# Two residual, layer-normalised graph layers: edge attention, then graph convolution

A Trainium2 kernel in raw Bass, and a series of changes to it. Each change is traced through the code, then its result is given.

The kernel is raw engine code: five engine streams run over 11 blocks of up to 128 rows, and semaphores alone order them. The sync queue loads the adjacency, features and weights. ACT takes the high half of each split operand and DVE the low remainder, so that PE can multiply in two or three passes. PE sums neighbours for the first layer, then accumulates 12 units of `mix` through four PSUM banks in the order of `MIX_ORDER`, with the edge-attention matmuls placed between slices of that list. Pool builds constants and looks up candidate edges by indirect DMA. At the end `weigh` and `correct` form each output block in one of six banks (the last block also takes `tr[0]`), ACT and DVE normalise it in a `y4` slot, and the block is stored.

## The inputs

The reference program's inputs, by name, type and shape:

~~~text
x: float32 [1354, 512]
adj: float32 [1354, 1354]
L0_gnn_rel_pair_index: int32 [10000, 2]
L0_gnn_Wq: float32 [512, 512]
L0_gnn_bq: float32 [512]
L0_gnn_Wk: float32 [512, 512]
L0_gnn_bk: float32 [512]
L1_gnn_weight: float32 [512, 512]
L1_gnn_bias: float32 [512]
~~~

## The kernel

This version passes the check below. Parts that the changes do not touch are left out, as marked.

~~~python
import numpy as np
import concourse.bass as bass
from concourse import mybir
from contextlib import ExitStack
N = 1354
H = 512
E = 10000
HEADS = 8
DK = H // HEADS
P = 128
T = (N + P - 1) // P
LAST = N - (T - 1) * P
NP = T * P
KF = H // P
EP = P
EC = -(-E // EP)
SLOTS = 64
TOP = 8
LOOKED = 47
LEFT = EC - LOOKED
EB = 4
LOOKS = (LEFT + EB - 1) // EB
HOT_PARTS = 3
FIRST_PARTS = ((0, 3), (3, 6), (6, 9), (9, T))
WORDS_BEFORE = {2: (2,), 3: (3,), 4: (4,), 5: (5, 6), 6: (7, 8), 7: (9, 10)}
CASTS_AFTER = {0: (4,), 1: (5,), 2: (6,), 3: (7, 8), 4: (9,), 5: (10,)}
LOOKS_IN = {8: (0, 1, 2, 3), 9: (4, 5, 6, 7)}
LOOK_AT = (0, 3, 6, 9)
MIX_ORDER = [(u, k) for u in range(2) for k in range(T - 1)] + [(u, T - 1) for u in range(2)] + [(u, k) for u in range(2, 12) for k in range(T)]
OUT_ORDER = (*range(5), T - 1, *range(5, T - 1))
BIAS_ROW = SLOTS - 1
SPANS = [(0, 512), (512, 1024), (1024, N)]
UNITS = KF * len(SPANS)
HALF = H // 2
LAST_PARTS = ((0, 320), (320, H))
OUTS = 6
EARLY = 4
RING = 3
YS = 4
GW = H + 2
XS = 64.0
WS = 256.0
WQS = 16.0
TINY = float(np.float32(1e-7))
A0 = float(np.float32(np.exp(-1e-7)))
EPS = 1e-5
FAR = 4096.0
GONE = -1e30
def resnorm_graph(nc, x, adj, pairs, pairs_left, b_qk, w1, b1, adj_t, adj_cols, wq_t, wk_t, adj_diag, out):
    f32, f16, i32 = mybir.dt.float32, mybir.dt.float16, mybir.dt.int32
    i16, u8 = mybir.dt.int16, mybir.dt.uint8
    ALU, ACT, AX = mybir.AluOpType, mybir.ActivationFunctionType, mybir.AxisListType
    width = [P] * (T - 1) + [LAST]
    with ExitStack() as ctx:
        def sb(name, shape, dt=f32):
            return ctx.enter_context(nc.sbuf_tensor(name, shape, dt))
        def sem(name):
            return ctx.enter_context(nc.semaphore(name))
        row_dram = nc.dram_tensor("row_dram", [LEFT * EP], f16, kind="Internal").ap()
        col_dram = nc.dram_tensor("col_dram", [LEFT * EP], u8, kind="Internal").ap()
        sums_dram = nc.dram_tensor("sums_dram", [NP, GW], f32, kind="Internal").ap()
        live_map = nc.dram_tensor("live_map", [N, N], f32, kind="Internal").ap()
# ... lines 63 to 145 left out
        def take(n):
            nonlocal at
            at += n
            return raw[:, at - n:at]
        EXTRA = SLOTS + 3
# ... lines 151 to 173 left out
        tr = [ctx.enter_context(nc.psum_tensor(f"tr{i}", [P, 512], f32)) for i in range(3)]
        tr16 = [b[:, :].bitcast(f16) for b in tr]
        acc = [ctx.enter_context(nc.psum_tensor(f"acc{i}", [P, 512], f32)) for i in range(5)]
        WORD, PRE, TOT, MANY, CMP = 0, EC, EC + TOP, EC + 2 * TOP, EC + 2 * TOP + 4
# ... lines 178 to 211 left out
        def rows(ap2d, t):
            return ap2d[t * P:t * P + width[t], :]
        KEYS = 1
        KEY_TURNS = 5
        ROWS = KEYS + T * KEY_TURNS
        HEAD_TURNS = 4
        TAIL = 5 + HEADS * HEAD_TURNS
        ROW_TURNS = TAIL + 9
        HALVES = ROWS + T * ROW_TURNS
        MIX = HALVES + 1
        MIX_TURNS = 2
        FINISHED = MIX + KF * MIX_TURNS
        ROW_STEPS = 8 + HEADS * 11 + 3 + 3
        def overflow(eng):
            eng.wait_ge(count_ready, 1)
            return eng.If(eng.value_load(count_i[0:1, 0:1], min_val=0, max_val=E) > SLOTS)
# ... lines 228 to 241 left out
        def general_pool(pool):
            pool.wait_ge(map_idx_ready, 1)
            pool.wait_ge(map_zeroed, 16 * T)
            for c in range(EC):
                nc.gpsimd.indirect_dma_start(
                    out=live_flat, out_offset=bass.IndirectOffsetOnAxis(ap=ed_idx[0:EP, c:c + 1], axis=0),
                    in_=ones[0:EP, 0:1], in_offset=None, bounds_check=N * N - 1, oob_is_err=False).then_inc(map_marked, 16)
                pool.wait_ge(map_marked, 16 * (c + 1))
            pool.wait_ge(turn, FINISHED)
# ... lines 251 to 301 left out
        def general_act(act):
            A = nc.scalar
# ... lines 304 to 333 left out
        def general_dve(dve):
            V = nc.vector
# ... lines 336 to 338 left out
            def step(ins):
                nonlocal k
                k += 1
                ins.then_inc(general_step, 1)
                dve.wait_ge(general_step, base + k)
# ... lines 344 to 431 left out
        def out_bank(t):
            return (acc[3], tr[1], acc[2], acc[4], acc[0], acc[1])[t % OUTS]
        def last_bank(half):
            return (out_bank(T - 1), tr[0])[half]
        def sum_bank(i):
            return (acc[0], acc[1], tr[2])[i % 3]
        def mix_bank(u):
            return acc[(2, 4, 0, 1)[u % 4]]
        def y4(t):
            return (y if t % 4 < 2 else xd)[:, t % 2, :]
        def edge_slice(n):
            return slice(n * EB * EP, min((n + 1) * EB, LEFT) * EP)
        @block.sync
        def _(sp):
            sp.dma_start(ed_i[:], pairs.rearrange("(p c) two -> p c two", p=EP)).then_inc(edges_loaded, 16)
            for g, (a, b) in enumerate(FIRST_PARTS):
                sp.dma_start(stage[:, 0:2, a * P:b * P],
                             adj_t[0:2].rearrange("t p c -> p t c")[:, :, a * P:b * P]).then_inc(first_loaded[g], 16)
                if g < 3:
                    sp.dma_start(x_sb[:, a:b, :], x[a * P:b * P, :].rearrange("(t p) h -> p t h", p=P)).then_inc(x_loaded[g], 16)
            sp.dma_start(x_sb[:, T - 2, :], rows(x, T - 2)).then_inc(x_loaded[3], 16)
            sp.dma_start(x_sb[0:64, T - 1, :], x[(T - 1) * P:(T - 1) * P + 64, :]).then_inc(x_loaded[3], 16)
            sp.wait_ge(pad_zeroed, 1)
            sp.dma_start(x_sb[64:LAST, T - 1, :], x[(T - 1) * P + 64:N, :]).then_inc(x_loaded[3], 16)
            def load_adj(t):
                if t >= RING + 2:
                    sp.wait_ge(adj_cast, t - RING - 1)
                elif t >= RING:
                    sp.wait_ge(first_cast, len(FIRST_PARTS))
                sp.dma_start(stage[:, t % RING, :], adj_t[t]).then_inc(adj_loaded[t % RING], 16)
            load_adj(2)
            sp.wait_ge(edges_split, 2)
            sp.dma_start(row_dram.rearrange("(c p) -> c p", c=LEFT), row16[:]).then_inc(row_stored, 16)
            sp.dma_start(col_dram.rearrange("(c p) -> c p", c=LEFT), col8[:]).then_inc(col_stored, 16)
            load_adj(3)
            load_adj(4)
            load_adj(5)
            load_adj(6)
            sp.wait_ge(row_stored, 16)
            sp.dma_start(hot[:, :], row_dram.partition_broadcast(P)).then_inc(row_spread, 16)
            load_adj(7)
            sp.wait_ge(col_stored, 16)
            sp.dma_start(cols[:, :], col_dram.partition_broadcast(P)).then_inc(col_spread, 16)
            for t in range(8, T):
                load_adj(t)
            sp.dma_start(bias_row[:, :], b1.rearrange("(o h) -> o h", o=1)).then_inc(bias_row_loaded, 16)
            sp.dma_start(bias_col[:, :, :], b_qk).then_inc(bias_loaded, 16)
            sp.wait_ge(adj_cast, T - 2)
            sp.dma_start(w1_raw, w1.rearrange("(k p) o -> p k o", p=P)).then_inc(w1_loaded, 16)
            sp.dma_start(wT[:, 0], wq_t.rearrange("(k p) o -> p k o", p=P)).then_inc(wq_loaded, 16)
            sp.dma_start(wT[:, 1], wk_t.rearrange("(k p) o -> p k o", p=P)).then_inc(wk_loaded, 16)
            sp.wait_ge(bias_split, 2)
            sp.dma_start(stackR[BIAS_ROW:BIAS_ROW + 1, :, :], bias_hl[:, :, :]).then_inc(biased, 16)
            with overflow(sp):
                general_sp(sp)
            for n, t in enumerate(OUT_ORDER[:-1]):
                sp.wait_ge(z_normed, n + 1)
                sp.dma_start(rows(out, t), y4(n)[0:width[t]]).then_inc(out_stored[n % 4], 16)
            sp.wait_ge(z_normed, T)
            sp.wait_ge(z_half_normed, 1)
            sp.dma_start(rows(out, OUT_ORDER[-1])[0:64, :], y4(T - 1)[0:64, :]).then_inc(last_stored[0], 16)
            for b in range(4):
                sp.wait_ge(out_stored[b], 16 * len(range(b, T - 1, 4)))
            for half in range(2):
                sp.wait_ge(last_stored[half], 16)
        @block.gpsimd
        def _(pool):
            nc.gpsimd.memset(x_sb[64:P, T - 1, :], 0.0).then_inc(pad_zeroed, 1)
            pool.wait_ge(pad_zeroed, 1)
            nc.gpsimd.memset(eps[:], EPS).then_inc(consts, 1)
            nc.gpsimd.memset(ones16[:], 1.0).then_inc(pool_step, 1)
            nc.gpsimd.memset(ones[:], 1.0).then_inc(pool_step, 1)
            nc.gpsimd.memset(ident[:], 0.0).then_inc(pool_step, 1)
            pool.wait_ge(pool_step, 3)
            nc.gpsimd.affine_select(out=ident16[:], in_=ones16[:], compare_op=ALU.is_equal, fill=0.0,
                                    base=0, pattern=[[-1, P]], channel_multiplier=1).then_inc(consts, 1)
            for k in range(T):
                nc.gpsimd.memset(power[:, k:k + 1], float(2 ** k)).then_inc(consts, 1)
            nc.gpsimd.memset(bit_eye[:, :, P:P + 1], 1.0).then_inc(consts, 1)
            nc.gpsimd.iota(row_no[:], pattern=[[P, T]], base=0, channel_multiplier=1,
                           allow_small_or_imprecise_dtypes=True).then_inc(consts, 1)
            nc.gpsimd.affine_select(out=ident[:], in_=ident[:], compare_op=ALU.not_equal, fill=1.0,
                                    base=0, pattern=[[-1, P]], channel_multiplier=1).then_inc(slot_consts, 1)
            nc.gpsimd.affine_select(out=below16[:], in_=ones16[:], compare_op=ALU.is_gt, fill=0.0,
                                    base=0, pattern=[[1, P]], channel_multiplier=-1).then_inc(slot_consts, 1)
            nc.gpsimd.iota(slot_of[:].rearrange("p (a b) -> p a b", a=2), pattern=[[0, 2], [1, SLOTS]], base=0, channel_multiplier=0,
                           allow_small_or_imprecise_dtypes=True).then_inc(slot_consts, 1)
            nc.gpsimd.memset(earlier[:], 1.0).then_inc(late_consts, 1)
            for half in range(2):
# ... lines 521 to 528 left out
            for c in range(LOOKED):
                nc.gpsimd.indirect_dma_start(
                    out=ed_adj[0:EP, c:c + 1], out_offset=None, in_=adj_flat,
                    in_offset=bass.IndirectOffsetOnAxis(ap=ed_idx[0:EP, c:c + 1], axis=0)).then_inc(edges_looked_up, 16)
            pool.wait_ge(edges_looked_up, 16 * LOOKED)
            nc.gpsimd.memset(stackL[0:64, :], 1.0).then_inc(ones_laid, 1)
            pool.wait_ge(top_ready, 1)
            for c in range(TOP):
                nc.gpsimd.indirect_dma_start(
                    out=found[0:EP, c:c + 1], out_offset=None, in_=adj_flat,
                    in_offset=bass.IndirectOffsetOnAxis(ap=top_i[0:EP, 3, c:c + 1], axis=0)).then_inc(top_found, 16)
            pool.wait_ge(slot_idx_ready, 1)
            nc.gpsimd.indirect_dma_start(
# ... lines 542 to 564 left out
        def _(act):
            def cast_adj(t):
                act.wait_ge(adj_loaded[t % RING], 16 * (t // RING + (t % RING == 2)))
                nc.scalar.copy(adjT[:, :, t * P:(t + 1) * P],
                               stage[:, t % RING, :].rearrange("p (k i) -> p k i", k=T)).then_inc(adj_cast, 1)
            def cast_first(g):
                a, b = FIRST_PARTS[g]
                act.wait_ge(first_loaded[g], 16)
                nc.scalar.copy(adjT[:, a:b, 0:2 * P].rearrange("p k (t i) -> p t k i", t=2),
                               stage[:, 0:2, a * P:b * P].rearrange("p t (k i) -> p t k i", i=P)).then_inc(first_cast, 1)
            def root(s, floor):
                return nc.scalar.activation(s[:, 10:11], s[:, 7:8], ACT.Sqrt, bias=floor)
            def high_x(g):
                act.wait_ge(x_loaded[g], 16 if g < 3 else 48)
                for t in range(*FIRST_PARTS[g]):
                    nc.scalar.mul(xs[:, 0, t, :], x_sb[:, t, :], XS).then_inc(x_hi, 1)
# ... lines 581 to 585 left out
            for k in range(T):
                nc.scalar.mul(bit_eye[:, k, 0:P], ident16[:], float(2 ** k)).then_inc(bit_eye_ready, 1)
            for g in range(len(FIRST_PARTS)):
                cast_first(g)
# ... lines 590 to 592 left out
            for i in range(T):
                act.wait_ge(moments_ready, i + 1)
                act.wait_ge(coefs_ready, i + 1)
                root(st[:, i % 2], eps_row[:, i:i + 1]).then_inc(root_ready, 1)
                act.dma_start(sums_dram[i * P:(i + 1) * P, 0:H], y4(i)).then_inc(y_stored[i % YS], 16)
                for t in CASTS_AFTER.get(i, ()):
                    cast_adj(t)
# ... lines 600 to 606 left out
            def mix_high(u):
                i, j = SPANS[u // KF]
                act.wait_ge(mix_done, u + 1)
                nc.scalar.mul(mix[:, 0, u % KF, i:j], mix_bank(u)[:, 0:j - i], 1.0 / XS).then_inc(mix_hi, 1)
# ... lines 611 to 617 left out
            act.wait_ge(bias_row_loaded, 16)
            nc.scalar.mul(bias_hl[:, 0], bias_row[:, :], WS).then_inc(bias_split, 1)
            for u in range(3):
                mix_high(u)
            act.wait_ge(w1_loaded, 16)
            nc.scalar.mul(whl[:, 0], w1_raw, WS).then_inc(w1_hi, 1)
            for u in range(3, 5):
                mix_high(u)
# ... lines 626 to 651 left out
            act.wait_ge(change_ready, 1)
            nc.scalar.mul(stackR[64:P, 0, :], dx1[64:P, :], WS).then_inc(right_hi, 1)
            act.wait_ge(dS_done, 1)
            nc.scalar.mul(stackR[0:BIAS_ROW, 0, :], tr[2][0:BIAS_ROW, :], 1.0 / XS).then_inc(right_hi, 1)
            mix_high(11)
            with overflow(act):
                general_act(act)
            for t in range(T):
                act.wait_ge(z_moments, t + 1)
                root(st[:, t % 2], eps[:]).then_inc(z_root, 1)
                act.wait_ge(z_stats, t + 1)
                part = y4(t) if t < T - 1 else y4(t)[:, 0:HALF]
                nc.scalar.activation(part, part, ACT.Identity, bias=st[:, t % 2, 9:10],
                                     scale=st[:, t % 2, 8:9]).then_inc(z_normed, 1)
            act.wait_ge(z_normed, T)
            act.wait_ge(z_half_normed, 1)
            act.dma_start(rows(out, OUT_ORDER[-1])[64:P, :], y4(T - 1)[64:P, :]).then_inc(last_stored[1], 16)
        @block.vector
        def _(dve):
            steps = 0
            def step(ins):
                nonlocal steps
                steps += 1
                ins.then_inc(dve_step, 1)
                dve.wait_ge(dve_step, steps)
            V = nc.vector
            dve.wait_ge(edges_loaded, 16)
            e_i, e, o2, eok = ed_i[0:EP], ed[0:EP], ok2[0:EP], ed_ok[0:EP]
            step(V.tensor_copy(e, e_i))
            step(V.tensor_scalar(o2, e, 0.0, float(N), ALU.is_lt, ALU.mult))
            step(V.tensor_tensor(e, e, o2, ALU.add))
            step(V.tensor_scalar(o2, e, float(N), None, ALU.is_lt))
# ... lines 684 to 689 left out
            def edge_keys():
                step(V.tensor_tensor(eok, e[:, :, 0], e[:, :, 1], ALU.not_equal))
                step(V.tensor_tensor(eok, eok, ein, ALU.mult))
                step(V.scalar_tensor_tensor(ed_key[0:EP], e[:, :, 0], 2048.0, e[:, :, 1], ALU.mult, ALU.add))
                step(V.scalar_tensor_tensor(ed_key[0:EP], ed_key[0:EP], 1.0, eok, ALU.add, ALU.mult))
            def split_left():
                dve.wait_ge(left_loaded, 16)
                step(V.tensor_copy(left, left_i))
                step(V.tensor_scalar(left_n.bitcast(f32), left, 0.0, float(N), ALU.is_lt, ALU.mult))
                step(V.tensor_tensor(left, left, left_n.bitcast(f32), ALU.add))
                step(V.tensor_copy(left_n, left))
                step(V.tensor_scalar(left_n, left_n, P - 1, None, ALU.bitwise_and))
                V.tensor_copy(row16[:], left_n[:, :, 0]).then_inc(edges_split, 1)
                V.tensor_copy(col8[:], left_n[:, :, 1]).then_inc(edges_split, 1)
            def edge_bits():
                whole, block_no = ed_n[0:EP, LOOKED:EC], ed_block[0:EP, LOOKED:EC]
                step(V.tensor_copy(whole, e[:, LOOKED:EC, 1]))
                step(V.tensor_scalar(block_no, whole, 7, 15, ALU.logical_shift_right, ALU.bitwise_and))
                step(V.tensor_scalar(block_no, block_no, 127, 1 << 23, ALU.add, ALU.mult))
                step(V.tensor_copy(ed_bit[0:EP, LOOKED:EC], block_no.bitcast(f32)))
            def split_x(t):
                dve.wait_ge(x_hi, t + 1)
                V.scalar_tensor_tensor(xs[:, 1, t, :], x_sb[:, t, :], XS, xs[:, 0, t, :],
                                       ALU.mult, ALU.subtract).then_inc(x_lo, 1)
            def fold(i):
                bank, new = tr[i % 2], fold_in[:, i % 2, :]
                dve.wait_ge(words_done, i + 1)
                V.tensor_copy(counts[:, i, 0:1], bank[:, P:P + 1]).then_inc(dve_step, 1)
                (V.scalar_tensor_tensor(folded[:] if i == 0 else new, ident16[:], diag_bit[:, i:i + 1], bank[:, 0:P], ALU.mult, ALU.add)
                 ).then_inc(words_folded, 1)
                if i:
                    dve.wait_ge(words_folded, i + 1)
                    V.tensor_tensor(folded[:], folded[:], new, ALU.bitwise_or).then_inc(dve_step, 1)
                nonlocal steps
                steps += 2 if i else 1
            def coefs(ts):
                dve.wait_ge(dve_step, steps)
                col = slice(ts[0], ts[-1] + 1)
                step(V.scalar_tensor_tensor(gain[:, col], counts[:, col, 0], XS, two_c0[:, col], ALU.mult, ALU.add))
                step(V.reciprocal(gain[:, col], gain[:, col]))
                step(V.tensor_tensor(inv[:, col], gain[:, col], neg_c0[:, col], ALU.mult))
                step(V.tensor_scalar(inv[:, col], inv[:, col], 1.0, None, ALU.add))
                V.scalar_tensor_tensor(eps_row[:, col], inv[:, col], EPS, inv[:, col], ALU.mult, ALU.mult).then_inc(coefs_ready, len(ts))
            def moments(s, v):
                step(V.bn_stats(s[:, 0:6], v))
                return V.bn_aggr(s[:, 6:8], s[:, 0:6])
            def scale_shift(s):
                step(V.reciprocal(s[:, 8:9], s[:, 10:11]))
                return V.tensor_scalar(s[:, 9:10], s[:, 6:7], -1.0, s[:, 8:9], ALU.mult, ALU.mult)
            def hot_part(n):
                a, b = LEFT * EP * n // HOT_PARTS, LEFT * EP * (n + 1) // HOT_PARTS
                dve.wait_ge(row_spread, 16)
                V.tensor_scalar(hot[:, a:b], hot[:, a:b], row_no[:, 0:1], None, ALU.is_equal).then_inc(hot_ready, 1)
            def pick(n):
                dve.wait_ge(looked, n + 1)
                dve.wait_ge(col_spread, 16)
                part, bank = edge_slice(n), tr[n % 2]
                V.scalar_tensor_tensor(hot[:, part], cols[:, part], row_no[:, 0:1], bank[:, 0:part.stop - part.start],
                                       ALU.is_equal, ALU.mult).then_inc(picked, 1)
            def mix_low(u):
                i, j = SPANS[u // KF]
                dve.wait_ge(mix_hi, u + 1)
                V.scalar_tensor_tensor(mix[:, 1, u % KF, i:j], mix_bank(u)[:, 0:j - i], 1.0 / XS, mix[:, 0, u % KF, i:j],
                                       ALU.mult, ALU.subtract).then_inc(mix_lo, 1)
            fits = slot[:, 8:9]
            dve.wait_ge(consts, 4 + T)
# ... lines 756 to 768 left out
            def add_sums(i):
                dve.wait_ge(sums_done, i + 1)
                dve.wait_ge(coefs_ready, i + 1)
                if i >= YS:
                    dve.wait_ge(x1_ready, i - YS + 1)
                    dve.wait_ge(y_stored[i % YS], 16 * (i // YS))
                V.scalar_tensor_tensor(y4(i), sum_bank(i)[:, :], gain[:, i:i + 1], x_sb[:, i, :],
                                       ALU.mult, ALU.add).then_inc(y_ready, 1)
                dve.wait_ge(y_ready, i + 1)
                if i >= 2:
                    dve.wait_ge(x1_ready, i - 1)
                moments(st[:, i % 2], y4(i)).then_inc(moments_ready, 1)
            def scale_shift_of(i):
                dve.wait_ge(root_ready, i + 1)
                scale_shift(st[:, i % 2]).then_inc(stats_ready, 1)
            def low_x1(i):
                dve.wait_ge(x1_hi, i + 1)
                V.scalar_tensor_tensor(x1s[:, 1, i, :], x_sb[:, i, :], XS, x1s[:, 0, i, :],
                                       ALU.mult, ALU.subtract).then_inc(x1_lo, 1)
            word, bit, cand, ekey = ed_word[0:EP], ed_bit[0:EP, LOOKED:EC], ed_cand[0:EP], ed_key[0:EP]
            best, ti, got = top_key[0:EP], top_i[0:EP], found[0:EP]
            def left_candidates():
                dve.wait_ge(selected, 1)
                step(V.tensor_copy(word, acc[3][0:EP, WORD:WORD + LEFT]))
                step(V.tensor_tensor(word, word, bit, ALU.bitwise_and))
                step(V.scalar_tensor_tensor(cand[:, LOOKED:EC], word, 0.0, ekey[:, LOOKED:EC], ALU.is_gt, ALU.mult))
            def top_candidates():
                nonlocal steps
                dve.wait_ge(edges_looked_up, 16 * LOOKED)
                step(V.scalar_tensor_tensor(cand[:, 0:LOOKED], ed_adj[0:EP], 1.0, ekey[:, 0:LOOKED], ALU.is_equal, ALU.mult))
                step(V.max(best, cand))
                step(V.tensor_copy(ti[:, 0], best))
                step(V.tensor_scalar(ti[:, 1], ti[:, 0], 11, None, ALU.logical_shift_right))
                step(V.tensor_scalar(ti[:, 2], ti[:, 0], 2047, None, ALU.bitwise_and))
                V.tensor_copy(top3[0:EP, :, 0], ti[:, 1]).then_inc(dve_step, 1)
                V.tensor_scalar(top3[0:EP, :, 1], ti[:, 2], -1.0, None, ALU.add).then_inc(dve_step, 1)
                V.memset(top3[0:EP, :, 2], 1.0).then_inc(dve_step, 1)
                steps += 3
                step(V.scalar_tensor_tensor(pos[0:EP, 0], ti[:, 1], float(N), ti[:, 2], ALU.mult, ALU.add))
                V.tensor_scalar(ti[:, 3], pos[0:EP, 0], -1.0, 0.0, ALU.add, ALU.max).then_inc(top_ready, 1)
            for i in range(T):
                if i == T - 1:
# ... lines 811 to 814 left out
                if i == 6:
                    dve.wait_ge(dve_step, steps)
                    V.tensor_copy(table[:], folded[:]).then_inc(table_ready, 1)
                if i + 1 in WORDS_BEFORE:
                    coefs(WORDS_BEFORE[i + 1])
                looks = LOOKS_IN.get(i + 1, ())
                for n in looks[:1]:
                    pick(n)
                scale_shift_of(i)
                if i == T - 1:
                    top_candidates()
                for n in looks[1:2]:
                    pick(n)
                if i >= 1:
                    low_x1(i - 1)
                for n in looks[2:]:
                    pick(n)
                if 4 <= i < 4 + HOT_PARTS:
                    hot_part(i - 4)
            low_x1(T - 1)
            V.memset(mix[:, :, :, N:NP], 0.0)
            step(V.scalar_tensor_tensor(ed_junk[0:EP], cand, 0.0, ones[0:EP, 0:EC], ALU.is_gt, ALU.mult, accum_out=many[0:EP]))
            step(V.tensor_scalar(many16[0:EP], many[0:EP], float(TOP), None, ALU.is_gt))
            step(V.tensor_scalar(pos[0:EP, 2], best, 0.0, None, ALU.is_gt))
            for n in range(2):
                dve.wait_ge(wqk_hi_ready, n + 1)
                V.scalar_tensor_tensor(wqk_lo[n], wT[:, n], WQS, wqk_hi[n], ALU.mult, ALU.subtract).then_inc(wqk_lo_ready, 1)
                mix_low(n)
            dve.wait_ge(slot_consts, 3)
            step(V.tensor_copy(slot_no[:, :, :], slot_of[:, :].unsqueeze(2).broadcast_to([P, P, TOP])))
            dve.wait_ge(bias_loaded, 16)
            step(V.tensor_scalar(bias_q[:, :], bias_col[:, 0, :], XS * WQS, None, ALU.mult))
            mix_low(2)
            dve.wait_ge(bias_split, 1)
            V.scalar_tensor_tensor(bias_hl[:, 1], bias_row[:, :], WS, bias_hl[:, 0], ALU.mult, ALU.subtract).then_inc(bias_split, 1)
            dve.wait_ge(top_found, 16 * TOP)
            V.scalar_tensor_tensor(flag[0:EP], got, 1.0, pos[0:EP, 2], ALU.is_equal, ALU.mult).then_inc(flags_ready, 1)
            dve.wait_ge(flags_ready, 1)
            step(V.tensor_scalar(pos[0:EP, 2], flag[0:EP], -FAR, FAR, ALU.mult, ALU.add))
            dve.wait_ge(numbered, 1)
            tot = acc[3][:, TOT:TOT + TOP]
            step(V.tensor_tensor_scan(seen[:], ones[:, 0:TOP], tot, 0.0, ALU.mult, ALU.add))
            step(V.tensor_tensor(pos[:, 0], seen[:], tot, ALU.subtract))
            step(V.tensor_tensor(pos[:, 1], pos[:, 0], acc[3][:, PRE:PRE + TOP], ALU.add))
            step(V.tensor_tensor(pos16[0:EP], pos[0:EP, 1], pos[0:EP, 2], ALU.add))
            V.tensor_tensor(onehot[0:EP].rearrange("p (f c) -> p f c", f=P), pos16[0:EP].unsqueeze(1).broadcast_to([EP, P, TOP]),
                            slot_no[0:EP], ALU.is_equal).then_inc(onehot_ready, 1)
            dve.wait_ge(compacted, 1)
            step(V.tensor_copy(slot[:, 0:3], acc[3][:, CMP:CMP + 3]))
            V.tensor_copy(slot_i[:], slot[:, 0:2]).then_inc(slot_idx_ready, 1)
            step(V.scalar_tensor_tensor(total[:], acc[3][:, MANY:MANY + 1], 2.0 * SLOTS, seen[:, TOP - 1:TOP], ALU.mult, ALU.add))
            V.tensor_scalar(count_i[:], total[:], float(E), None, ALU.min).then_inc(count_ready, 1)
            step(V.tensor_scalar(fits, total[:], float(SLOTS), None, ALU.is_le))
            sub, key, valid = slot[:, 3:4], slot[:, 4:5], slot[:, 2:3]
            step(V.tensor_scalar(slot[:, 5:6], valid, -1.0, FAR, ALU.add, ALU.mult))
            step(V.tensor_tensor(sub, slot[:, 0:1], slot[:, 5:6], ALU.add))
            step(V.scalar_tensor_tensor(key, sub, 2048.0, slot[:, 1:2], ALU.mult, ALU.add))
            eye = ident[0:64, 0:64]
            step(V.tensor_scalar(spread[0:64, 0:64], eye, sub[0:64], None, ALU.mult))
            step(V.tensor_scalar(spread[0:64, 64:128], eye, sub[0:64], None, ALU.mult))
            V.tensor_scalar(spread[0:64, 128:192], eye, key[0:64], None, ALU.mult).then_inc(spread_ready, 1)
            dve.wait_ge(late_consts, 4)
            V.tensor_scalar(stackL[64:P, :], col_no[64:P, :], sub[64:P], None, ALU.is_equal).then_inc(low_ready, 1)
            mix_low(3)
            V.tensor_scalar(head_of[:, 0:1], row_no[:, 0:1], float(DK), None, ALU.is_lt)
            V.tensor_scalar(head_of[:, 1:2], row_no[:, 0:1], float(DK), None, ALU.is_ge)
            dve.wait_ge(subs_spread, 1)
            step(V.tensor_scalar(same, tr[0][:, 0:P], sub, None, ALU.is_equal))
            V.tensor_scalar(keq, tr[0][:, P:P + SLOTS], key, None, ALU.is_equal).then_inc(same_ready, 1)
            dve.wait_ge(same_ready, 1)
            dup_row, dup_key, rep, keep = small[:, 0:1], small[:, 1:2], small[:, 2:3], small[:, 3:4]
            junk = small[:, 16:80]
            step(V.tensor_tensor_reduce(out=junk, in0=same[:, 0:SLOTS], in1=earlier[:], scale=1.0, scalar=0.0,
                                        op0=ALU.mult, op1=ALU.max, accum_out=dup_row))
            step(V.tensor_tensor_reduce(out=junk, in0=keq, in1=earlier[:], scale=1.0, scalar=0.0,
                                        op0=ALU.mult, op1=ALU.max, accum_out=dup_key))
            step(V.scalar_tensor_tensor(rep, dup_row, 0.0, valid, ALU.is_equal, ALU.mult))
            step(V.tensor_tensor(rep, rep, fits, ALU.mult))
            step(V.scalar_tensor_tensor(keep, dup_key, 0.0, valid, ALU.is_equal, ALU.mult))
            dve.wait_ge(xobj_T, 1)
            mix_low(4)
            dve.wait_ge(xoT_hi, 1)
            V.scalar_tensor_tensor(xoT[:, 1], tr[2][:, 0:KF * SLOTS], XS, xoT[:, 0], ALU.mult, ALU.subtract).then_inc(xoT_ready, 1)
            dve.wait_ge(xsT_hi, 1)
            V.scalar_tensor_tensor(xsT[:, 1], tr[1][:, 0:KF * SLOTS], XS, xsT[:, 0], ALU.mult, ALU.subtract).then_inc(xsT_ready, 1)
            dve.wait_ge(w1_hi, 1)
            V.scalar_tensor_tensor(whl[:, 1], w1_raw, WS, whl[:, 0], ALU.mult, ALU.subtract).then_inc(w1_lo, 1)
            dve.wait_ge(q_done, 1)
            dve.wait_ge(keys_ready, 1)
# ... lines 904 to 917 left out
            V.tensor_tensor(spread[0:64].rearrange("p (h g) -> p h g", h=HEADS), eye.unsqueeze(1).broadcast_to([64, HEADS, SLOTS]),
                            sc[0:64].unsqueeze(2).broadcast_to([64, HEADS, SLOTS]), ALU.mult).then_inc(scores_ready, 1)
            step(V.tensor_scalar(keq, same[:, 0:SLOTS], -1.0, -GONE, ALU.add, ALU.mult))
            V.memset(score[:, :, SLOTS:SLOTS + 1], 0.0).then_inc(dve_step, 1)
            V.memset(score[:, :, SLOTS + 1:SLOTS + 2], TINY).then_inc(dve_step, 1)
            steps += 2
            step(V.tensor_copy(score[:, :, SLOTS + 2], sc))
# ... lines 925 to 928 left out
            step(V.reduce_max(top, score[:, :, 0:SLOTS + 2], AX.X))
            V.tensor_tensor(score, score, top.unsqueeze(2).broadcast_to([P, HEADS, EXTRA]), ALU.subtract).then_inc(exps_in, 1)
            mix_low(6)
            dve.wait_ge(gsub_in, 16)
# ... lines 933 to 984 left out
            dve.wait_ge(dT_hi, 1)
            V.scalar_tensor_tensor(dT[:, 1, :], tr[0][:, 0:KF * SLOTS], XS, dT[:, 0, :], ALU.mult, ALU.subtract).then_inc(dT_lo, 1)
            dve.wait_ge(right_hi, 1)
            V.scalar_tensor_tensor(stackR[64:P, 1, :], dx1[64:P, :], WS, stackR[64:P, 0, :], ALU.mult, ALU.subtract).then_inc(right_lo, 1)
            dve.wait_ge(right_hi, 2)
            V.scalar_tensor_tensor(stackR[0:BIAS_ROW, 1, :], tr[2][0:BIAS_ROW, :], 1.0 / XS, stackR[0:BIAS_ROW, 0, :],
# ... lines 991 to 994 left out
            def finish_stats(t):
                dve.wait_ge(z_root, t + 1)
                scale_shift(st[:, t % 2]).then_inc(z_stats, 1)
# ... lines 998 to 1029 left out
        def _(pe):
            mm = nc.tensor.matmul
            def keep_warm(n):
                for _ in range(n):
                    mm(tr[2][:, 0:P], ones16[:], ones16[:], start=True, stop=True)
            def words(t, ks):
                for k in ks:
                    last = mm(tr[t % 2][:, 0:P + 1], adjT[:, k, t * P:(t + 1) * P], bit_eye[:, k, :], start=(k == 0), stop=(k == T - 1))
                if ks[-1] == T - 1:
                    last.then_inc(words_done, 1)
            def all_words(t):
                pe.wait_ge(adj_cast, t - 1)
                pe.wait_ge(words_folded, t - 1)
                words(t, range(T))
            def sum_neighbours(i, ks, halves):
                for k in ks:
                    for half in halves:
                        last = mm(sum_bank(i)[:, :], adjT[0:width[k], k, i * P:(i + 1) * P], xs[0:width[k], half, k, :],
                                  start=(k == 0 and half == 0), stop=(k == T - 1 and half == 1))
                    if k == T - 1 and half == 1:
                        last.then_inc(sums_done, 1)
            def look(n):
                part = edge_slice(n)
                if n == 0:
                    pe.wait_ge(words_folded, T)
                    pe.wait_ge(table_ready, 1)
                pe.wait_ge(hot_ready, -(-part.stop * HOT_PARTS // (LEFT * EP)))
                if n >= 2:
                    pe.wait_ge(picked, n - 1)
                mm(tr[n % 2][:, 0:part.stop - part.start], table[:], hot[:, part], start=True, stop=True).then_inc(looked, 1)
            pe.wait_ge(consts, 4 + T)
            keep_warm(72)
# ... lines 1062 to 1075 left out
            def select(n):
                pe.wait_ge(picked, n + 1)
                for c in range(n * EB, min((n + 1) * EB, LEFT)):
                    last = mm(acc[3][0:EP, WORD + c:WORD + c + 1], hot[:, c * EP:(c + 1) * EP], ones16[:, 0:1], start=True, stop=True)
                if n == LOOKS - 1:
                    last.then_inc(selected, 1)
            for i in range(2, T):
                for t in WORDS_BEFORE.get(i, ()):
# ... lines 1084 to 1087 left out
                for n, (a, b) in enumerate(zip(LOOK_AT, LOOK_AT[1:] + (T,))):
# ... lines 1089 to 1091 left out
                    if i == T - 1 and n == 1:
                        for c in range(LOOKS):
                            select(c)
            def mix_rows(first, last):
                for u, k in MIX_ORDER[first:last]:
                    i, j = SPANS[u // KF]
                    f = u % KF
                    if k == 0 and 2 <= u < 4:
                        pe.wait_ge(y_ready, T - 3 + u)
                    elif k == 0 and u >= 4:
                        pe.wait_ge(mix_lo, u - 3)
                    if u == 0:
                        pe.wait_ge(x1_lo, k + 1)
                    for half in range(2):
                        ins = mm(mix_bank(u)[:, 0:j - i], x1s[0:width[k], half, k, f * P:(f + 1) * P], adjT[0:width[k], k, i:j],
                                 start=(k == 0 and half == 0), stop=(k == T - 1 and half == 1))
                    if k == T - 1:
                        ins.then_inc(mix_done, 1)
# ... lines 1110 to 1112 left out
            mm(acc[3][:, MANY:MANY + 1], ones16[0:EP, :], many16[0:EP, :], start=True, stop=True)
            mm(acc[3][:, TOT:TOT + TOP], ones16[0:EP, :], flag[0:EP, :], start=True, stop=True).then_inc(numbered, 1)
            mix_rows(43, 49)
            pe.wait_ge(onehot_ready, 1)
# ... lines 1117 to 1131 left out
            last.then_inc(xsub_T, 1)
            mix_rows(64, 67)
            def project(bank, n, rows_T):
                hi, lo = wqk_hi[n], wqk_lo[n]
                for o in range(KF):
                    for k in range(KF):
                        for m, (w, a) in enumerate(((hi, 0), (hi, 1), (lo, 0))):
                            last = mm(bank[:, o * SLOTS:(o + 1) * SLOTS], w[:, k, o * P:(o + 1) * P],
                                      rows_T[:, a, k * SLOTS:(k + 1) * SLOTS], start=(k == 0 and m == 0), stop=(k == KF - 1 and m == 2))
                return last
            pe.wait_ge(xoT_ready, 1)
            pe.wait_ge(wqk_lo_ready, 2)
            project(tr[2], 1, xoT).then_inc(k_done, 1)
            pe.wait_ge(xsT_ready, 1)
            project(tr[1], 0, xsT).then_inc(q_done, 1)
            mix_rows(67, 72)
            pe.wait_ge(qk_read, 1)
            for k in range(KF):
                last = mm(tr[2][:, 2 * k:2 * k + 2], qk[:, k].rearrange("p two g -> p (two g)"), head_of, start=True, stop=True)
            last.then_inc(dots_done, 1)
            mix_rows(72, 77)
            pe.wait_ge(scores_ready, 1)
            mm(tr[1][:, :], ones[0:64, :], spread[0:64, :], start=True, stop=True).then_inc(scores_spread, 1)
            mm(tr[2][:, HEADS:HEADS + 1], same[0:64, :], small[0:64, 3:4], start=True, stop=True).then_inc(live_done, 1)
            mix_rows(77, 100)
            pe.wait_ge(shares_ready, 1)
            mm(tr[2][:, :], vsame[0:64, :], xobj[0:64, :], start=True, stop=True).then_inc(mixed, 1)
            mix_rows(100, 126)
            pe.wait_ge(change_ready, 1)
            for k in range(KF):
                last = nc.tensor.transpose(tr[0][:, k * SLOTS:(k + 1) * SLOTS], dx1[0:64, k * P:(k + 1) * P], ident[0:64, 0:64])
            last.then_inc(change_T, 1)
            mix_rows(126, 131)
            pe.wait_ge(dT_lo, 1)
            pe.wait_ge(w1_lo, 1)
            for k in range(KF):
                for n, (a, b) in enumerate(((0, 0), (0, 1), (1, 0))):
                    last = mm(tr[2][0:64, :], dT[:, a, k * SLOTS:(k + 1) * SLOTS], whl[:, b, k, :],
                              start=(k == 0 and n == 0), stop=(k == KF - 1 and n == 2))
            last.then_inc(dS_done, 1)
            mix_rows(131, UNITS * T)
            def weigh(bank, n, columns):
                t = OUT_ORDER[n]
                for k in range(KF):
                    for m, (a, b) in enumerate(((0, 0), (0, 1), (1, 0))):
                        last = mm(bank, mix[:, a, k, t * P:(t + 1) * P], whl[:, b, k, columns], start=(k == 0 and m == 0), stop=False)
                return last
            for n in range(EARLY):
                pe.wait_ge(mix_lo, (4, 4, 9, 10)[n])
                last = weigh(out_bank(n)[:, :], n, slice(0, H))
            last.then_inc(early_read, 1)
            with overflow(pe):
                for n in range(EARLY):
                    mm(out_bank(n)[:, :], ones16[:], whl[:, 0, 0, :], start=False, stop=True)
                general_pe(pe)
                for n in range(EARLY):
                    weigh(out_bank(n)[:, :], n, slice(0, H))
            def correct(bank, n, columns):
                t = OUT_ORDER[n]
                if n == 0:
                    pe.wait_ge(cols_laid, 1)
                    pe.wait_ge(low_ready, 1)
                    pe.wait_ge(right_hi, 2)
                    pe.wait_ge(right_lo, 2)
                    pe.wait_ge(biased, 16)
                for half in range(2):
                    last = mm(bank, stackL[:, t * P:(t + 1) * P], stackR[:, half, columns], start=False, stop=(half == 1))
                last.then_inc(out_done, 1)
            for n in range(EARLY):
                correct(out_bank(n)[:, :], n, slice(0, H))
            for n in range(EARLY, T):
                if n >= OUTS:
                    pe.wait_ge(z_ready, n - OUTS + 1)
                else:
                    pe.wait_ge(mix_lo, (4, 4, 9, 10, 11, 12)[n])
                if n < T - 1:
                    weigh(out_bank(n)[:, :], n, slice(0, H))
# ... lines 1209 to 1212 left out
_INS = ['x', 'adj', 'pairs', 'pairs_left', 'L0_gnn_b_qk', 'L1_gnn_weight', 'L1_gnn_bias', 'adj_T', 'adj_cols', 'L0_gnn_Wq_T', 'L0_gnn_Wk_T', 'adj_diag']
# ... lines 1214 to 1230 left out
def kernel(**inputs):
# ... lines 1232 to 1238 left out
    for name in _INS:
        a = _np.ascontiguousarray(inputs[name])
        arrays[f"in_{name}"] = a
        args.append(nc.dram_tensor(f"in_{name}", a.shape, _mybir.dt.from_np(a.dtype), kind="ExternalInput").ap())
    args.append(nc.dram_tensor("out_0", (N, H), _mybir.dt.float32, kind="ExternalOutput").ap())
# ... lines 1244 to 1247 left out
~~~

## The check

Each version is built for the chip and then run in the instruction-level simulator with its race detector on. The run must end, and the outputs must be finite and agree with the reference within bounds. A version can fail by a data race (a PSUM bank conflict among them), a semaphore race, a deadlock, NaN or inf, wrong values, a read of memory that it has not written, or a refusal by the build. The simulator fills memory that was never written with NaN and refuses most reads of bytes that still belong to an earlier tile.

## Change 1, to the kernel above

~~~diff
--- before.py
+++ after.py
@@ -487,9 +487,8 @@
             for n, t in enumerate(OUT_ORDER[:-1]):
                 sp.wait_ge(z_normed, n + 1)
                 sp.dma_start(rows(out, t), y4(n)[0:width[t]]).then_inc(out_stored[n % 4], 16)
-            sp.wait_ge(z_normed, T)
             sp.wait_ge(z_half_normed, 1)
-            sp.dma_start(rows(out, OUT_ORDER[-1])[0:64, :], y4(T - 1)[0:64, :]).then_inc(last_stored[0], 16)
+            sp.dma_start(rows(out, OUT_ORDER[-1])[:, HALF:H], y4(T - 1)[:, HALF:H]).then_inc(last_stored[0], 16)
             for b in range(4):
                 sp.wait_ge(out_stored[b], 16 * len(range(b, T - 1, 4)))
             for half in range(2):
@@ -664,8 +663,7 @@
                 nc.scalar.activation(part, part, ACT.Identity, bias=st[:, t % 2, 9:10],
                                      scale=st[:, t % 2, 8:9]).then_inc(z_normed, 1)
             act.wait_ge(z_normed, T)
-            act.wait_ge(z_half_normed, 1)
-            act.dma_start(rows(out, OUT_ORDER[-1])[64:P, :], y4(T - 1)[64:P, :]).then_inc(last_stored[1], 16)
+            act.dma_start(rows(out, OUT_ORDER[-1])[:, 0:HALF], y4(T - 1)[:, 0:HALF]).then_inc(last_stored[1], 16)
         @block.vector
         def _(dve):
             steps = 0
~~~

The change stores the last output block as two column halves, the right from the sync queue after `z_half_normed` and the left from the scalar queue after `z_normed` reaches `T`, instead of two row halves. Two things are to be checked: whether `z_half_normed` alone covers every write to `y4(T - 1)[:, HALF:H]`, and whether the two stores together fill all rows and columns of that block.

ACT gives `z_normed` once per position, 11 times. Its `part` is `y4(t)` for positions 0 to 9 and `y4(t)[:, 0:HALF]` for position 10. `y4(10)` is `xd[:, 0, :]`, last used by position 6, and sync's store loop has already waited for `z_normed` 10, so that older write is over. The eleventh increment signs only for columns 0 to 255. The store being replaced read all 512 columns behind `z_normed` and `z_half_normed`, so the right columns rest on `z_half_normed`. Sync keeps that wait and now reads only those columns. ACT keeps `act.wait_ge(z_normed, T)` and reads only the columns its own activation wrote. Each queue waits for the half it reads.

`OUT_ORDER[-1]` is 9, whose width is 128, so both sides of each store have 128 rows. The columns are `HALF:H` and `0:HALF`, 256 each, which cover 512 without overlap. Each store adds 16 to its own `last_stored` semaphore, and sync still waits for 16 on both. The block is written whole.

Verdict: it passes the check.

Result: the version passed the check.

## Change 2, on top of change 1

~~~diff
--- before.py
+++ after.py
@@ -34,7 +34,7 @@
 HALF = H // 2
 LAST_PARTS = ((0, 320), (320, H))
 OUTS = 6
-EARLY = 4
+EARLY = 2
 RING = 3
 YS = 4
 GW = H + 2
@@ -1175,7 +1175,6 @@
                         last = mm(bank, mix[:, a, k, t * P:(t + 1) * P], whl[:, b, k, columns], start=(k == 0 and m == 0), stop=False)
                 return last
             for n in range(EARLY):
-                pe.wait_ge(mix_lo, (4, 4, 9, 10)[n])
                 last = weigh(out_bank(n)[:, :], n, slice(0, H))
             last.then_inc(early_read, 1)
             with overflow(pe):
~~~

The change lowers `EARLY` from four to two and drops the `mix_lo` wait before each early `weigh`. Two things are to be checked: whether the waits inside `mix_rows` already order `weigh` into `acc[3]` and `tr[1]` after the `mix_low` calls it depends on, and whether positions 2 and 3 still wait for `mix_lo` before writing `acc[2]` and `acc[4]`.

`out_bank(0)` and `out_bank(1)` are `acc[3]` and `tr[1]`, which `mix_bank` never returns. Blocks 0 and 1 read columns 0 to 255 of `mix`, in the span that units 0 to 3 fill. Unit 11 starts at entry 22 + 9·11 = 121 of `MIX_ORDER`, inside `mix_rows(100, 126)`, and there `pe.wait_ge(mix_lo, u - 3)` asks for 8. The dropped waits for these two positions asked for 4, later in PE's stream. They were already met, so dropping them removes no order, and `mix_low(0)` to `mix_low(3)` are finished.

With `EARLY` at 2, positions 2 and 3 enter `for n in range(EARLY, T)`. Both are below `OUTS`, so they wait for `(4, 4, 9, 10, 11, 12)[n]`, which is 9 and 10. These counts follow the last reads of `acc[2]` (unit 8) and `acc[4]` (unit 9). Their matmuls end at entries 98 and 109, issued long before, so the waits can be met. `early_read` still gets one increment, and the overflow branch repeats only positions 0 and 1. Both places hold.

Verdict: it passes the check.

Result: the version passed the check.

## Change 3, to the kernel above

~~~diff
--- before.py
+++ after.py
@@ -829,24 +829,48 @@
                     low_x1(i - 1)
                 for n in looks[2:]:
                     pick(n)
-                if 4 <= i < 4 + HOT_PARTS:
-                    hot_part(i - 4)
+                if 3 <= i < 3 + HOT_PARTS:
+                    hot_part(i - 3)
+                if i == 6:
+                    dve.wait_ge(dve_step, steps)
+                    V.tensor_copy(table[:], folded[:]).then_inc(table_ready, 1)
+                    dve.wait_ge(slot_consts, 3)
+                    step(V.tensor_copy(slot_no[:, :, :], slot_of[:, :].unsqueeze(2).broadcast_to([P, P, TOP])))
+            word, bit, cand, ekey = ed_word[0:EP], ed_bit[0:EP, LOOKED:EC], ed_cand[0:EP], ed_key[0:EP]
+            best, ti, got = top_key[0:EP], top_i[0:EP], found[0:EP]
+            dve.wait_ge(selected, 1)
+            step(V.tensor_copy(word, acc[3][0:EP, WORD:WORD + LEFT]))
+            step(V.tensor_tensor(word, word, bit, ALU.bitwise_and))
+            step(V.scalar_tensor_tensor(cand[:, LOOKED:EC], word, 0.0, ekey[:, LOOKED:EC], ALU.is_gt, ALU.mult))
+            dve.wait_ge(edges_looked_up, 16 * LOOKED)
+            step(V.scalar_tensor_tensor(cand[:, 0:LOOKED], ed_adj[0:EP], 1.0, ekey[:, 0:LOOKED], ALU.is_equal, ALU.mult))
+            step(V.max(best, cand))
+            step(V.tensor_copy(ti[:, 0], best))
+            step(V.tensor_scalar(ti[:, 1], ti[:, 0], 11, None, ALU.logical_shift_right))
+            step(V.tensor_scalar(ti[:, 2], ti[:, 0], 2047, None, ALU.bitwise_and))
+            V.tensor_copy(top3[0:EP, :, 0], ti[:, 1]).then_inc(dve_step, 1)
+            V.tensor_scalar(top3[0:EP, :, 1], ti[:, 2], -1.0, None, ALU.add).then_inc(dve_step, 1)
+            V.memset(top3[0:EP, :, 2], 1.0).then_inc(dve_step, 1)
+            steps += 3
+            step(V.scalar_tensor_tensor(pos[0:EP, 0], ti[:, 1], float(N), ti[:, 2], ALU.mult, ALU.add))
+            V.tensor_scalar(ti[:, 3], pos[0:EP, 0], -1.0, 0.0, ALU.add, ALU.max).then_inc(top_ready, 1)
             low_x1(T - 1)
             V.memset(mix[:, :, :, N:NP], 0.0)
             step(V.scalar_tensor_tensor(ed_junk[0:EP], cand, 0.0, ones[0:EP, 0:EC], ALU.is_gt, ALU.mult, accum_out=many[0:EP]))
             step(V.tensor_scalar(many16[0:EP], many[0:EP], float(TOP), None, ALU.is_gt))
             step(V.tensor_scalar(pos[0:EP, 2], best, 0.0, None, ALU.is_gt))
+            mix_low(0)
+            dve.wait_ge(w1_hi, 1)
+            V.scalar_tensor_tensor(whl[:, 1], w1_raw, WS, whl[:, 0], ALU.mult, ALU.subtract).then_inc(w1_lo, 1)
+            dve.wait_ge(bias_split, 1)
+            V.scalar_tensor_tensor(bias_hl[:, 1], bias_row[:, :], WS, bias_hl[:, 0], ALU.mult, ALU.subtract).then_inc(bias_split, 1)
             for n in range(2):
                 dve.wait_ge(wqk_hi_ready, n + 1)
                 V.scalar_tensor_tensor(wqk_lo[n], wT[:, n], WQS, wqk_hi[n], ALU.mult, ALU.subtract).then_inc(wqk_lo_ready, 1)
-                mix_low(n)
-            dve.wait_ge(slot_consts, 3)
-            step(V.tensor_copy(slot_no[:, :, :], slot_of[:, :].unsqueeze(2).broadcast_to([P, P, TOP])))
+                mix_low(n + 1)
             dve.wait_ge(bias_loaded, 16)
             step(V.tensor_scalar(bias_q[:, :], bias_col[:, 0, :], XS * WQS, None, ALU.mult))
-            mix_low(2)
-            dve.wait_ge(bias_split, 1)
-            V.scalar_tensor_tensor(bias_hl[:, 1], bias_row[:, :], WS, bias_hl[:, 0], ALU.mult, ALU.subtract).then_inc(bias_split, 1)
+            mix_low(3)
             dve.wait_ge(top_found, 16 * TOP)
             V.scalar_tensor_tensor(flag[0:EP], got, 1.0, pos[0:EP, 2], ALU.is_equal, ALU.mult).then_inc(flags_ready, 1)
             dve.wait_ge(flags_ready, 1)
@@ -875,7 +899,7 @@
             V.tensor_scalar(spread[0:64, 128:192], eye, key[0:64], None, ALU.mult).then_inc(spread_ready, 1)
             dve.wait_ge(late_consts, 4)
             V.tensor_scalar(stackL[64:P, :], col_no[64:P, :], sub[64:P], None, ALU.is_equal).then_inc(low_ready, 1)
-            mix_low(3)
+            mix_low(4)
             V.tensor_scalar(head_of[:, 0:1], row_no[:, 0:1], float(DK), None, ALU.is_lt)
             V.tensor_scalar(head_of[:, 1:2], row_no[:, 0:1], float(DK), None, ALU.is_ge)
             dve.wait_ge(subs_spread, 1)
~~~

The change moves `hot_part`, `slot_no`, `bias_hl` and several `mix_low` calls earlier, and adds inline copies of the `table`, candidate and `w1_lo` code beside the existing ones. Two things are to be checked: whether the `mix_done` count behind `mix_low(3)` is reachable before `flags_ready` is given, and whether every write of `table`, `top_i` and `whl` is ordered against their readers.

Unit 3 occupies entries 33 to 43 of `MIX_ORDER`, so its `mix_done` increment sits on entry 43, in `mix_rows(43, 49)`. PE prints that behind the matmul that reads `flag`. `mix_low(3)` needs `mix_high(3)`, which needs `mix_done` 4, yet it now precedes DVE's write of `flag`. That is a circular wait, or else a read of unwritten `flag`. It lies behind the loop, so an earlier fault is met first.

At the head of `i == 6` DVE copies `folded` to `table` and gives `table_ready` 1; the end of the same iteration copies again. `look(0)` asks only for `table_ready` 1, and `look(0)` and `look(1)` each need `hot_ready` 1, given at `i == 3`. Neither waits for `picked`. DVE's second copy waits only for `dve_step`; its first `looked` wait is `pick(0)`, at `i == 7`. So `look(1)`, into `tr[1]`, reads `table` unordered with that write: a data race. Nothing between the copies writes `folded`, so a chip would rewrite equal values here; the circle would still harm it.

Verdict: it fails with a data race.

Result: the version failed with a data race.

~~~text
RaceCondition: Single-core race (core 0)
WRITE(table) without proper synchronization with prior op READ(table) which is PE instruction #377, but this WRITE is only synchronized with PE instructions through #347.
Prior Instruction I-3051 :  PE Matmult wait:S[hot_ready]>=1 out=[dt.float32@tr1_set:[[512, 128], [1, 512]]] in=[dt.float16@hot_set+512:[[4096, 128], [1, 512]], dt.float16@table_set:[[128, 128], [1, 128]]] start_tensor_calc=True stop_tensor_calc=True tile_size=(128, 128) tile_position=(0, 0)  update:S[looked]++1
Current Instruction I-1461 : DVE TensorCopy wait:S[dve_step]>=88 out=[dt.float16@table_set:[[128, 128], [1, 128]]] in=[dt.int16@folded_set:[[128, 128], [1, 128]]]  update:S[table_ready]++1
~~~

## Change 4, to the kernel above

This one passes the check and is taken as given; later changes start from it.

~~~diff
--- before.py
+++ after.py
@@ -1177,7 +1177,6 @@
                         last = mm(bank, mix[:, a, k, t * P:(t + 1) * P], whl[:, b, k, columns], start=(k == 0 and m == 0), stop=False)
                 return last
             for n in range(EARLY):
-                pe.wait_ge(mix_lo, (4, 4, 9, 10)[n])
                 last = weigh(out_bank(n)[:, :], n, slice(0, H))
             last.then_inc(early_read, 1)
             with overflow(pe):
~~~

## Change 5, on top of change 4

~~~diff
--- before.py
+++ after.py
@@ -1144,24 +1144,24 @@
             project(tr[2], 1, xoT).then_inc(k_done, 1)
             pe.wait_ge(xsT_ready, 1)
             project(tr[1], 0, xsT).then_inc(q_done, 1)
-            mix_rows(67, 72)
+            mix_rows(55, 60)
             pe.wait_ge(qk_read, 1)
             for k in range(KF):
                 last = mm(tr[2][:, 2 * k:2 * k + 2], qk[:, k].rearrange("p two g -> p (two g)"), head_of, start=True, stop=True)
             last.then_inc(dots_done, 1)
-            mix_rows(72, 77)
+            mix_rows(60, 65)
             pe.wait_ge(scores_ready, 1)
             mm(tr[1][:, :], ones[0:64, :], spread[0:64, :], start=True, stop=True).then_inc(scores_spread, 1)
             mm(tr[2][:, HEADS:HEADS + 1], same[0:64, :], small[0:64, 3:4], start=True, stop=True).then_inc(live_done, 1)
-            mix_rows(77, 100)
+            mix_rows(65, 84)
             pe.wait_ge(shares_ready, 1)
             mm(tr[2][:, :], vsame[0:64, :], xobj[0:64, :], start=True, stop=True).then_inc(mixed, 1)
-            mix_rows(100, 126)
+            mix_rows(84, 111)
             pe.wait_ge(change_ready, 1)
             for k in range(KF):
                 last = nc.tensor.transpose(tr[0][:, k * SLOTS:(k + 1) * SLOTS], dx1[0:64, k * P:(k + 1) * P], ident[0:64, 0:64])
             last.then_inc(change_T, 1)
-            mix_rows(126, 131)
+            mix_rows(111, 116)
             pe.wait_ge(dT_lo, 1)
             pe.wait_ge(w1_lo, 1)
             for k in range(KF):
@@ -1169,7 +1169,7 @@
                     last = mm(tr[2][0:64, :], dT[:, a, k * SLOTS:(k + 1) * SLOTS], whl[:, b, k, :],
                               start=(k == 0 and n == 0), stop=(k == KF - 1 and n == 2))
             last.then_inc(dS_done, 1)
-            mix_rows(131, UNITS * T)
+            mix_rows(116, UNITS * T)
             def weigh(bank, n, columns):
                 t = OUT_ORDER[n]
                 for k in range(KF):
~~~

The change renumbers the `mix_rows` ranges issued after the two `project` calls, so that they start at 55 instead of 67 and run contiguously to the end. Two things are to be checked: whether every entry of `MIX_ORDER` is issued exactly once, so that `mix_done` counts finished units, and whether `acc[2]` and `acc[4]` are fully read before the early `weigh` calls write them.

`MIX_ORDER` has 20 + 2 + 110 = 132 entries. Unit 5 starts at 22 + 3·11 = 55, so entries 55 to 65 are (5, 0) to (5, 10) and 66 is (6, 0). `mix_rows(64, 67)`, ahead of the projections, issues (5, 9), (5, 10) and (6, 0). `mix_rows(55, 60)` then starts unit 5 again.

The first (5, 10) brings `mix_done` to 6. That releases `mix_high(5)`, where ACT reads `mix_bank(5)`, which is `acc[4]`; `mix_low(5)` reads it afterwards, behind DVE's wait on `q_done`. At the second (5, 0) PE waits for `mix_lo` of u - 3 = 2, which covers `mix_low(0)` and `mix_low(1)` only. The waits on `xoT_ready`, `wqk_lo_ready` and `xsT_ready` count no read of unit 5. PE therefore writes `acc[4]` with ACT's read unordered against it. The Trainium skill's PSUM page says two engines on one bank and quadrant collide, corrupting reads.

A second fault comes later: `mix_rows(65, 84)` reissues (5, 10), so `mix_done` runs one ahead of the units. The early `weigh` calls stand behind all these ranges, so the conflict on `acc[4]` is met before them.

Verdict: it fails with a data race.

Result: the version failed with a data race.

~~~text
PsumBankConflict: PSUM bank conflict (core 0): PE WRITE(acc4) and the earlier Activation READ(acc4) both use PSUM bank 7, partitions 0-31, and nothing orders them: the earlier instruction is Activation instruction #100 and engine PE is only synchronized with Activation instructions through #94. Two engines may not access one 2048-byte PSUM bank within the same 32-partition quadrant at the same time, reads included and whether or not their bytes overlap (here partitions 0-127 on Activation and 0-127 on PE): the bank is one single-ported RAM per partition and the hardware does not arbitrate. On trn2 the NEFF runs to completion and NRT reports TRAINIUM_NC_ERROR_TYPE_PSUM_COLLISION (NRT_EXEC_COMPLETED_WITH_ERR, code 1004), a colliding read can return corrupted data and a colliding Activation or DVE write is mostly dropped; measured for every pairing of a PE write, an Activation read or write and a DVE read or write in one block, clean across quadrants and across banks. Order the two with a semaphore wait, or put them on different banks. (neuron-cc's scheduler fences such pairs, in a pass concourse does not run; Tile serializes the accesses to each PSUM bank.)
[cut]
~~~
